# A change to a kernel

A Trainium2 kernel in raw Bass. Each change is traced through the code before it is run; then its result is given, and at the end why.

## The inputs

From the reference program:

~~~python
kernel_name = 'mk_dlrm_tower_d1_rec_r8_9929d6'
~~~

The reference program's inputs, by name, type and shape:

~~~text
dense_ctx: float32 [1024, 16]
ids: int32 [1024, 32]
tbl_0: float32 [12500, 32]
tbl_1: float32 [1250, 32]
tbl_2: float32 [125000, 32]
tbl_3: float32 [12500, 32]
tbl_4: float32 [12500, 32]
tbl_5: float32 [12500, 32]
tbl_6: float32 [1000, 32]
tbl_7: float32 [125000, 32]
tbl_8: float32 [125000, 32]
tbl_9: float32 [12500, 32]
tbl_10: float32 [1000, 32]
tbl_11: float32 [1000, 32]
tbl_12: float32 [1000, 32]
tbl_13: float32 [1000, 32]
tbl_14: float32 [1000, 32]
tbl_15: float32 [1250, 32]
tbl_16: float32 [125000, 32]
tbl_17: float32 [1250, 32]
tbl_18: float32 [1000, 32]
tbl_19: float32 [125000, 32]
tbl_20: float32 [125000, 32]
tbl_21: float32 [125000, 32]
tbl_22: float32 [1000, 32]
tbl_23: float32 [1250, 32]
tbl_24: float32 [1250, 32]
tbl_25: float32 [12500, 32]
tbl_26: float32 [1250, 32]
tbl_27: float32 [1250, 32]
tbl_28: float32 [1000, 32]
tbl_29: float32 [1000, 32]
tbl_30: float32 [1000, 32]
tbl_31: float32 [1250, 32]
W_top1: float32 [145, 512]
b_top1: float32 [512]
W_top2: float32 [512, 256]
b_top2: float32 [256]
W_top3: float32 [256, 1]
L0_rec_W0: float32 [128, 1024]
L0_rec_b0: float32 [128]
L0_rec_W1: float32 [128, 2048]
L0_rec_b1: float32 [128]
L0_rec_W2: float32 [1, 2048]
L0_rec_b2: float32 [1]
~~~

## The kernel

This version passes the check below.

~~~python
from contextlib import ExitStack
import concourse.bass as bass
from concourse import mybir
F32 = mybir.dt.float32
F32R = mybir.dt.float32r
I32 = mybir.dt.int32
ALU = mybir.AluOpType
ACT = mybir.ActivationFunctionType
AX_X = mybir.AxisListType.X
P = 128
BANK = 512
BATCH, FIELDS, DIM = 1024, 32, 32
HID = 64
CHUNK = 1024
ROWS = CHUNK // DIM
CHUNKS = BATCH * DIM // CHUNK
QUADS = P // FIELDS
PART = CHUNK // QUADS
GATHERS = PART // DIM
ROLLS = 4
H_ROLL = 16
UNROLL = 4
PAIR = 2
PAIRS0 = ROLLS // PAIR
PAIRS1 = ROLLS
RING = 3
SPLIT_RING = 2
DENSE = 16
TOP1, TOP2 = 512, 256
M1, M2 = TOP1 // P, TOP2 // P
BATCH_HALVES = BATCH // BANK
def x_shift(quad, b):
    return ROLLS * quad + b
def first0(c):
    return (c - 1) * (PAIRS0 + PAIRS1) + PAIRS0 if not isinstance(c, int) or c > 0 else 0
def first1(c):
    return c * (PAIRS0 + PAIRS1) + PAIRS0 + (0 if is_last(c) else PAIRS0)
def slot0(c):
    return first0(c) % RING if isinstance(c, int) else first0(1) % RING
def slot1(c):
    return first1(c) % RING if isinstance(c, int) else first1(1) % RING
def is_last(c):
    return isinstance(c, int) and c == CHUNKS - 1
def is_first(c):
    return isinstance(c, int) and c == 0
def not_first(c, n=1):
    return not isinstance(c, int) or c >= n
def y_partition(j):
    return FIELDS * j
assert (PAIRS0 + PAIRS1) % RING == 0 and PAIRS1 % SPLIT_RING == 0
def build_tower(nc, gather_ids, row_base, table, w0, w0_swapped, w1_whole, w1_split, w2, b0, b1, b2,
                dense_t, wt1a, wt1b, bt1, wt2, bt2, wt3, out):
    with ExitStack() as ctx:
        def sb(name, shape, dt=F32):
            return ctx.enter_context(nc.sbuf_tensor(name, shape, dt))
        def psum(name, cols):
            return ctx.enter_context(nc.psum_tensor(name, [P, cols], F32))
        def sem(name):
            return ctx.enter_context(nc.semaphore(name))
        eye_dram = nc.dram_tensor("eye_dram", [QUADS * FIELDS], F32).ap()
        x_dram = nc.dram_tensor("x_dram", [CHUNKS, 2, FIELDS, CHUNK], F32).ap()
        w0_sb = sb("w0_sb", [P, ROLLS, P])
        w16_sb = sb("w16_sb", [P, QUADS, P], F32R)
        w1_sb = sb("w1_sb", [P, PAIRS1 * PAIR, P])
        w1_hi = sb("w1_hi", [P, PAIRS1 * PAIR, P], F32R)
        w1_lo = sb("w1_lo", [P, PAIRS1 * PAIR, P], F32R)
        w2_sb = sb("w2_sb", [P, 2, P])
        b0_sb = sb("b0_sb", [P, 1])
        b1_sb = sb("b1_sb", [P, 1])
        b2_sb = sb("b2_sb", [P, 1])
        eye_row = sb("eye_row", [1, QUADS * FIELDS])
        quad_ones = sb("quad_ones", [P, FIELDS])
        wt1a_sb = sb("wt1a_sb", [P, TOP1])
        wt1b_sb = sb("wt1b_sb", [P, TOP1])
        wt2_sb = sb("wt2_sb", [P, M1, TOP2])
        wt3_sb = sb("wt3_sb", [P, M2])
        bt1_sb = sb("bt1_sb", [P, M1])
        bt2_sb = sb("bt2_sb", [P, M2])
        ids_sb = sb("ids_sb", [P, CHUNKS * GATHERS], I32)
        base_sb = sb("base_sb", [P, UNROLL * GATHERS], I32)
        rows_sb = sb("rows_sb", [P, UNROLL * GATHERS], I32)
        table_warm = sb("table_warm", [P, 1])
        gathered = sb("gathered", [P, UNROLL, PART])
        x_part16 = sb("x_part16", [P, 2, PART])
        x_base = sb("x_base", [P, 2, CHUNK])
        x_roll = sb("x_roll", [P, 2, ROLLS, CHUNK])
        h_roll = sb("h_roll", [P, 2, ROLLS, CHUNK])
        raw16 = sb("raw16", [P, PART])
        hi16 = sb("hi16", [P, PART], F32R)
        lo16 = sb("lo16", [P, PART], F32R)
        prod = sb("prod", [P, RING, PAIR, CHUNK])
        raw = sb("raw", [P, PAIR, CHUNK])
        prod_hi = sb("prod_hi", [P, SPLIT_RING, PAIR, CHUNK], F32R)
        prod_lo = sb("prod_lo", [P, SPLIT_RING, PAIR, CHUNK], F32R)
        direct = sb("direct", [P, 2, CHUNK])
        h2 = sb("h2", [P, 2, BANK])
        h2x = sb("h2x", [P, UNROLL, PART])
        z2_sb = sb("z2_sb", [P, PART])
        z2_sum = sb("z2_sum", [P, CHUNKS // UNROLL * (PART // DIM)])
        top_a = sb("top_a", [P, BATCH])
        top_b = sb("top_b", [P, BATCH])
        early = h_roll[:, 1, 0:3, :].rearrange("p a (t n) -> p (a t) n", n=P)
        w0_swap, w16_raw, w16_swap, w16_rest = [early[:, 4 * k:4 * (k + 1), :] for k in range(4)]
        w1_raw = early[:, 16:24, :]
        mlp1 = h_roll[:, 0, :, :]
        mlp1_hi = prod_hi[:, :, :, :].rearrange("p s k n -> p (s k) n")
        mlp1_lo = prod_lo[:, :, :, :].rearrange("p s k n -> p (s k) n")
        wt2_hi = w1_hi[:, :, :].rearrange("p t n -> p (t n)").rearrange("p (k n) -> p k n", n=TOP2)
        wt2_lo = w1_lo[:, :, :].rearrange("p t n -> p (t n)").rearrange("p (k n) -> p k n", n=TOP2)
        mlp2 = x_roll[:, 0, 0:M2, :]
        y_sb = direct[:, 0, 0:BANK]
        z0_ps = psum("z0_ps", CHUNK)
        z1_ps = psum("z1_ps", CHUNK)
        u_ps = psum("u_ps", PART)
        z2_ps = psum("z2_ps", PART)
        mlp_ps = psum("mlp_ps", 2 * BANK)
        mlp_banks = [t[:, k * BANK:(k + 1) * BANK] for t in (z0_ps, mlp_ps, z1_ps) for k in range(2)]
        ids_loaded = sem("ids_loaded")
        rows_made = sem("rows_made")
        gather_done = [sem(f"gather_done{u}") for u in range(UNROLL)]
        x_stored = [sem(f"x_stored{s}") for s in range(2)]
        x_base_loaded = [sem(f"x_base_loaded{s}") for s in range(2)]
        x_part16_loaded = [sem(f"x_part16_loaded{s}") for s in range(2)]
        x_roll_loaded = [[sem(f"x_roll_loaded{s}_{b}") for b in range(ROLLS)] for s in range(2)]
        w0_loaded = sem("w0_loaded")
        w1_loaded = sem("w1_loaded")
        biases_loaded = sem("biases_loaded")
        mlp_loaded = sem("mlp_loaded")
        w16_loaded = sem("w16_loaded")
        w0_ready = sem("w0_ready")
        w16_summed = sem("w16_summed")
        w16_hi_ready = sem("w16_hi_ready")
        w16_rest_ready = sem("w16_rest_ready")
        w16_rest_placed = sem("w16_rest_placed")
        w16_ready = sem("w16_ready")
        w1_hi_ready = sem("w1_hi_ready")
        w1_ready = sem("w1_ready")
        eye_zeroed = sem("eye_zeroed")
        eye_made = sem("eye_made")
        eye_stored = sem("eye_stored")
        ones_ready = sem("ones_ready")
        top_b_zeroed = sem("top_b_zeroed")
        raw16_ready = sem("raw16_ready")
        hi16_ready = sem("hi16_ready")
        lo16_ready = sem("lo16_ready")
        pairs16_used = sem("pairs16_used")
        first_tile_ready = sem("first_tile_ready")
        prod_ready = sem("prod_ready")
        prod_used = sem("prod_used")
        raw_ready = sem("raw_ready")
        hi_ready = sem("hi_ready")
        lo_ready = sem("lo_ready")
        split_used = sem("split_used")
        u_done = sem("u_done")
        z2_done = sem("z2_done")
        h1_ready = sem("h1_ready")
        h1_rolled = [[sem(f"h1_rolled{s}_{a}") for a in range(1, ROLLS)] for s in range(2)]
        direct0_ready = sem("direct0_ready")
        direct1_ready = sem("direct1_ready")
        h2_ready = sem("h2_ready")
        h2x_ready = sem("h2x_ready")
        direct_summed = sem("direct_summed")
        z2_relu = sem("z2_relu")
        z2_summed = sem("z2_summed")
        z2_row = [sem(f"z2_row{j}") for j in range(BATCH_HALVES)]
        mlp_done = sem("mlp_done")
        mlp_relu = sem("mlp_relu")
        mlp1_rounded = sem("mlp1_rounded")
        mlp1_split = sem("mlp1_split")
        wt2_hi_ready = sem("wt2_hi_ready")
        wt2_ready = sem("wt2_ready")
        y_ready = [sem(f"y_ready{j}") for j in range(BATCH_HALVES)]
        y_stored = sem("y_stored")
        def wait(eng, s, value):
            if not isinstance(value, int) or value > 0:
                eng.wait_ge(s, value)
        def settled(eng, value):
            return value if isinstance(value, int) else eng.snap(eng.to_reg(value))
        def over_chunks(eng, step):
            groups = CHUNKS // UNROLL
            for u in range(UNROLL):
                step(u, u, 0)
            with eng.Fori(1, groups - 1) as group:
                for u in range(UNROLL):
                    step(group * UNROLL + u, u, group)
            for u in range(UNROLL):
                step((groups - 1) * UNROLL + u, u, groups - 1)
        def row_of_z2(eng, j, u):
            groups = CHUNKS // UNROLL // BATCH_HALVES
            rows = PART // DIM
            sums = slice(j * groups * rows, (j + 1) * groups * rows)
            row = top_b[0:1, u * BATCH // UNROLL:(u + 1) * BATCH // UNROLL].rearrange("p (q g) -> p q g", q=QUADS)
            eng.dma_start(row[:, :, sums], z2_sum[FIELDS * u:FIELDS * u + QUADS, sums]).then_inc(z2_row[j], 16)
        def half_batch(top, j):
            cols = BATCH // (UNROLL * QUADS) // BATCH_HALVES
            return top.rearrange("p (a g) -> p a g", a=UNROLL * QUADS)[:, :, j * cols:(j + 1) * cols]
        block = ctx.enter_context(nc.Block())
        @block.gpsimd
        def _(pool):
            nc.gpsimd.memset(eye_row[:, :], 0.0).then_inc(eye_zeroed, 1)
            pool.wait_ge(eye_zeroed, 1)
            nc.gpsimd.memset(eye_row[:, 0:(QUADS - 1) * (FIELDS + 1) + 1:FIELDS + 1], 1.0).then_inc(eye_made, 1)
            pool.wait_ge(ids_loaded, 32)
            def gather_group(group):
                cols = UNROLL * GATHERS
                made = settled(pool, group + 1)
                freed = [0 if isinstance(group, int) else settled(pool, (group - 1) * UNROLL + u + 1)
                         for u in range(UNROLL)]
                for u in range(UNROLL):
                    wait(pool, gather_done[u], 16 * GATHERS * group)
                nc.gpsimd.tensor_tensor(rows_sb[:, :], ids_sb[:, bass.ds(group * cols, cols)], base_sb[:, :],
                                        ALU.add).then_inc(rows_made, 1)
                pool.wait_ge(ids_loaded, 32)
                pool.wait_ge(rows_made, made)
                for u in range(UNROLL):
                    pool.wait_ge(ids_loaded, 32)
                    wait(pool, h2x_ready, freed[u])
                    for g in range(GATHERS):
                        col = u * GATHERS + g
                        nc.gpsimd.indirect_dma_start(
                            gathered[:, u, g * DIM:(g + 1) * DIM], None, table,
                            bass.IndirectOffsetOnAxis(ap=rows_sb[:, col:col + 1], axis=0),
                        ).then_inc(gather_done[u], 16)
            gather_group(0)
            with pool.Fori(1, CHUNKS // UNROLL) as group:
                gather_group(group)
        @block.sync
        def _(sp):
            def store_x(c, u, group):
                at = c * (2 * FIELDS * CHUNK)
                sp.wait_ge(gather_done[u], (group + 1) * (16 * GATHERS))
                for copy in range(2):
                    to = bass.AP(x_dram.tensor, at + copy * (FIELDS * CHUNK),
                                 [[CHUNK, FIELDS], [PART, QUADS], [1, PART]])
                    sp.dma_start(to, gathered[:, u, :]).then_inc(x_stored[u % 2], 16)
            def load_x(c, u):
                s = u % 2
                at = c * (2 * FIELDS * CHUNK)
                reuses = not_first(c, 2)
                stored = settled(sp, 16 * (c - s + 2))
                if reuses:
                    before = settled(sp, c - 1)
                    products0_before = settled(sp, first0(c - 2) + PAIRS0)
                    products1_before = [settled(sp, first1(c - 2) + b + 1) for b in range(ROLLS)]
                sp.wait_ge(x_stored[s], stored)
                if reuses:
                    sp.wait_ge(prod_ready, products0_before)
                sp.dma_start(x_base[:, s, :], bass.AP(x_dram.tensor, at, [[CHUNK, FIELDS], [0, QUADS], [1, CHUNK]])
                             ).then_inc(x_base_loaded[s], 16)
                for b in range(ROLLS):
                    if reuses:
                        sp.wait_ge(prod_ready, products1_before[b])
                        if b == 0 and is_first(c - 2):
                            sp.wait_ge(raw_ready, 1)
                    src = bass.AP(x_dram.tensor, at + x_shift(0, b) * CHUNK,
                                  [[CHUNK, FIELDS], [x_shift(1, 0) * CHUNK, QUADS], [1, CHUNK]])
                    sp.dma_start(x_roll[:, s, b, :], src).then_inc(x_roll_loaded[s][b], 16)
                if reuses:
                    sp.wait_ge(raw16_ready, before)
                sp.dma_start(x_part16[:, s, :], bass.AP(x_dram.tensor, at + FIELDS // 2 * CHUNK,
                                                        [[CHUNK, FIELDS], [PART, QUADS], [1, PART]])
                             ).then_inc(x_part16_loaded[s], 16)
            def step(c, u, group):
                store_x(c, u, group)
                load_x(c, u)
            sp.dma_start(ids_sb[:, :], gather_ids).then_inc(ids_loaded, 16)
            sp.wait_ge(eye_made, 1)
            sp.dma_start(eye_dram.rearrange("(o n) -> o n", o=1), eye_row[:, :]).then_inc(eye_stored, 16)
            sp.wait_ge(eye_stored, 16)
            sp.dma_start(quad_ones[:, :], bass.AP(eye_dram.tensor, 0, [[0, FIELDS], [FIELDS, QUADS], [1, FIELDS]])
                         ).then_inc(ones_ready, 16)
            over_chunks(sp, step)
            sp.wait_ge(top_b_zeroed, 1)
            for j in range(BATCH_HALVES):
                sp.wait_ge(z2_summed, CHUNKS // UNROLL // BATCH_HALVES * (j + 1))
                for u in range(UNROLL):
                    if j < BATCH_HALVES - 1 or u % 2 == 1:
                        row_of_z2(sp, j, u)
        @block.vector
        def _(dve):
            nc.vector.memset(top_b[:, :], 0.0).then_inc(top_b_zeroed, 1)
            dve.wait_ge(w0_loaded, 32)
            nc.vector.tensor_tensor(w0_sb[:, :, :], w0_sb[:, :, :], w0_swap, ALU.add).then_inc(w0_ready, 1)
            dve.wait_ge(w16_loaded, 32)
            nc.vector.tensor_tensor(w16_raw, w16_raw, w16_swap, ALU.add).then_inc(w16_summed, 1)
            dve.wait_ge(w16_summed, 1)
            nc.vector.tensor_copy(w16_sb[:, :, :], w16_raw).then_inc(w16_hi_ready, 1)
            dve.wait_ge(w16_hi_ready, 1)
            nc.vector.tensor_tensor(w16_rest, w16_raw, w16_sb[:, :, :], ALU.subtract).then_inc(w16_rest_ready, 1)
            def twice(ap):
                return ap.unsqueeze(1).to_broadcast([P, PAIR, CHUNK])
            def whole(n, slot, in0, in1):
                wait(dve, prod_used, n - RING + 1)
                nc.vector.tensor_tensor(prod[:, slot % RING, :, :], in0, in1, ALU.mult).then_inc(prod_ready, 1)
            def products0(c, u, group):
                s = u % 2
                dve.wait_ge(x_base_loaded[s], (c - s + 2) * 8)
                if is_first(c):
                    dve.wait_ge(x_roll_loaded[s][0], 16)
                    nc.vector.tensor_tensor(prod[:, 0, 0, :], x_base[:, s, :], x_roll[:, s, 0, :], ALU.mult
                                            ).then_inc(first_tile_ready, 1)
                    dve.wait_ge(x_roll_loaded[s][1], 16)
                    nc.vector.tensor_tensor(prod[:, 0, 1, :], x_base[:, s, :], x_roll[:, s, 1, :], ALU.mult
                                            ).then_inc(prod_ready, 1)
                for k in range(1 if is_first(c) else 0, PAIRS0):
                    for b in range(k * PAIR, (k + 1) * PAIR):
                        dve.wait_ge(x_roll_loaded[s][b], (c - s + 2) * 8)
                    whole(first0(c) + k, slot0(c) + k, twice(x_base[:, s, :]), x_roll[:, s, k * PAIR:(k + 1) * PAIR, :])
                dve.wait_ge(gather_done[u], (group + 1) * (16 * GATHERS))
                dve.wait_ge(x_part16_loaded[s], (c - s + 2) * 8)
                wait(dve, lo16_ready, c)
                nc.vector.tensor_tensor(raw16[:, :], gathered[:, u, :], x_part16[:, s, :], ALU.mult
                                        ).then_inc(raw16_ready, 1)
            def split_rest16(c):
                dve.wait_ge(hi16_ready, c + 1)
                wait(dve, pairs16_used, c)
                nc.vector.tensor_tensor(lo16[:, :], raw16[:, :], hi16[:, :], ALU.subtract).then_inc(lo16_ready, 1)
            def split_product(c, u, b):
                s = u % 2
                if b == 0:
                    for a in range(PAIR, ROLLS):
                        dve.wait_ge(h1_rolled[s][a - 1], (c - s + 2) * 16)
                wait(dve, lo_ready, c * PAIRS1 + b)
                nc.vector.tensor_tensor(raw[:, :, :], h_roll[:, s, PAIR:2 * PAIR, :], twice(x_roll[:, s, b, :]),
                                        ALU.mult).then_inc(raw_ready, 1)
            def split_rest(c, b):
                dve.wait_ge(hi_ready, c * PAIRS1 + b + 1)
                slot = b % SPLIT_RING
                nc.vector.tensor_tensor(prod_lo[:, slot, :, :], raw[:, :, :], prod_hi[:, slot, :, :], ALU.subtract
                                        ).then_inc(lo_ready, 1)
            def layer2(c, u, group):
                dve.wait_ge(u_done, c + 1)
                wait(dve, z2_done, group)
                nc.vector.tensor_tensor(h2x[:, u, :], u_ps[:, :], gathered[:, u, :], ALU.mult).then_inc(h2x_ready, 1)
            def sum_direct(c, u, group):
                dve.wait_ge(direct0_ready, c + 1)
                dve.wait_ge(direct1_ready, c + 1)
                rows = PART // DIM
                sums = top_a[:, u * BATCH // UNROLL:(u + 1) * BATCH // UNROLL].rearrange("p (q g) -> p q g", q=QUADS)
                nc.vector.tensor_reduce(sums[:, :, bass.ds(group * rows, rows)],
                                        direct[:, u % 2, :].rearrange("p (q r d) -> p q r d", q=QUADS, d=DIM),
                                        AX_X, ALU.add).then_inc(direct_summed, 1)
            def sum_z2(group):
                dve.wait_ge(z2_relu, group + 1)
                cols = PART // DIM
                nc.vector.tensor_reduce(z2_sum[:, bass.ds(group * cols, cols)],
                                        z2_sb[:, :].rearrange("p (r d) -> p r d", d=DIM),
                                        AX_X, ALU.add).then_inc(z2_summed, 1)
            def step(c, u, group):
                s = u % 2
                if not is_last(c):
                    products0(c + 1, (u + 1) % UNROLL, group if u < UNROLL - 1 else group + 1)
                dve.wait_ge(h1_ready, 2 * (c + 1))
                dve.wait_ge(h1_rolled[s][0], (c - s + 2) * 16)
                for b in range(ROLLS):
                    split_last = b == 0 and is_first(c)
                    if not split_last:
                        split_product(c, u, b)
                    if b == 0 and not is_last(c):
                        split_rest16(c + 1)
                    whole(first1(c) + b, slot1(c) + b, h_roll[:, s, 0:PAIR, :], twice(x_roll[:, s, b, :]))
                    if split_last:
                        split_product(c, u, b)
                    if b == 1 and not_first(c):
                        sum_direct(c - 1, (u - 1) % UNROLL, group if u else group - 1)
                    split_rest(c, b)
                    if b == 1 and not_first(c):
                        layer2(c - 1, (u - 1) % UNROLL, group if u else group - 1)
                    if b == 3 and u == 1 and not_first(c, UNROLL):
                        sum_z2(group - 1)
            dve.wait_ge(w16_rest_placed, 16)
            nc.vector.tensor_copy(w16_sb[:, :, :], w16_raw).then_inc(w16_ready, 1)
            products0(0, 0, 0)
            split_rest16(0)
            dve.wait_ge(w1_loaded, 48)
            nc.vector.tensor_copy(w1_hi[:, :, :], w1_raw).then_inc(w1_hi_ready, 1)
            dve.wait_ge(w1_hi_ready, 1)
            nc.vector.tensor_tensor(w1_lo[:, :, :], w1_raw, w1_hi[:, :, :], ALU.subtract).then_inc(w1_ready, 1)
            over_chunks(dve, step)
            layer2(CHUNKS - 1, UNROLL - 1, CHUNKS // UNROLL - 1)
            sum_direct(CHUNKS - 1, UNROLL - 1, CHUNKS // UNROLL - 1)
            sum_z2(CHUNKS // UNROLL - 1)
            dve.wait_ge(mlp_loaded, 16 * 7)
            dve.wait_ge(split_used, CHUNKS * PAIRS1)
            nc.vector.tensor_copy(wt2_hi, wt2_sb[:, :, :]).then_inc(wt2_hi_ready, 1)
            dve.wait_ge(wt2_hi_ready, 1)
            nc.vector.tensor_tensor(wt2_lo, wt2_sb[:, :, :], wt2_hi, ALU.subtract).then_inc(wt2_ready, 1)
            for n in range(BATCH_HALVES * M1):
                j, m = divmod(n, M1)
                cols = slice(j * BANK, (j + 1) * BANK)
                dve.wait_ge(mlp1_rounded, n + 1)
                nc.vector.tensor_tensor(mlp1_lo[:, m, cols], mlp1[:, m, cols], mlp1_hi[:, m, cols], ALU.subtract
                                        ).then_inc(mlp1_split, 1)
            n = BATCH_HALVES * (M1 + M2) + 1
            dve.wait_ge(mlp_done, n + 1)
            p = y_partition(1)
            nc.vector.tensor_copy(y_sb[p:p + 1, :], mlp_banks[n % len(mlp_banks)][p:p + 1, :]).then_inc(y_ready[1], 1)
        @block.tensor
        def _(pe):
            def mm(*args, **kw):
                return nc.tensor.matmul(*args, **kw)
            def over_banks(ps, weights, tile, start=False, stop=False):
                for j in range(CHUNK // BANK):
                    cols = slice(j * BANK, (j + 1) * BANK)
                    last = mm(ps[:, cols], weights, tile[:, cols], start=start, stop=stop)
                return last
            def whole(ps, n, slot, weights, start=False, stop=False):
                first = isinstance(n, int) and n == 0
                pe.wait_ge(first_tile_ready if first else prod_ready, 1 if first else n + 1)
                over_banks(ps, weights[:, 0, :], prod[:, slot % RING, 0, :], start=start)
                if first:
                    pe.wait_ge(prod_ready, 1)
                return over_banks(ps, weights[:, 1, :], prod[:, slot % RING, 1, :], stop=stop).then_inc(prod_used, 1)
            def split(ps, c, b, stop=False):
                pe.wait_ge(lo_ready, c * PAIRS1 + b + 1)
                slot = b % SPLIT_RING
                for k in range(PAIR):
                    t = b * PAIR + k
                    over_banks(ps, w1_hi[:, t, :], prod_hi[:, slot, k, :])
                    over_banks(ps, w1_hi[:, t, :], prod_lo[:, slot, k, :])
                    last = over_banks(ps, w1_lo[:, t, :], prod_hi[:, slot, k, :], stop=stop and k == PAIR - 1)
                return last.then_inc(split_used, 1)
            def layer0(c, u):
                wait(pe, h1_ready, 2 * c)
                wait(pe, direct0_ready, c)
                for k in range(PAIRS0):
                    whole(z0_ps, first0(c) + k, slot0(c) + k, w0_sb[:, k * PAIR:(k + 1) * PAIR, :], start=k == 0)
            def layer0_pairs16(c):
                pe.wait_ge(lo16_ready, c + 1)
                for q in range(QUADS):
                    cols = slice(q * PART, (q + 1) * PART)
                    mm(z0_ps[:, cols], w16_sb[:, q, :], hi16[:, :], start=False, stop=False)
                    last = mm(z0_ps[:, cols], w16_sb[:, q, :], lo16[:, :], start=False,
                              stop=(q + 1) * PART % BANK == 0)
                last.then_inc(pairs16_used, 1)
            def layer2_u(c, u):
                pe.wait_ge(h2_ready, 2 * (c + 1))
                wait(pe, h2x_ready, c)
                for t in range(2):
                    last = mm(u_ps[:, :], w2_sb[:, t, :], h2[:, u % 2, t * PART:(t + 1) * PART],
                              start=t == 0, stop=t == 1)
                last.then_inc(u_done, 1)
            def layer2_sum(h2x_count, z2_relu_count):
                pe.wait_ge(h2x_ready, h2x_count)
                wait(pe, z2_relu, z2_relu_count)
                for u in range(UNROLL):
                    last = mm(z2_ps[FIELDS * u:FIELDS * (u + 1), :], quad_ones[:, :], h2x[:, u, :],
                              start=True, stop=True)
                last.then_inc(z2_done, 1)
            def step(c, u, group):
                if not is_last(c):
                    layer0(c + 1, (u + 1) % UNROLL)
                    layer0_pairs16(c + 1)
                wait(pe, h2_ready, 2 * c)
                wait(pe, direct1_ready, c)
                for b in range(ROLLS):
                    whole(z1_ps, first1(c) + b, slot1(c) + b, w1_sb[:, b * PAIR:(b + 1) * PAIR, :], start=b == 0)
                    split(z1_ps, c, b, stop=b == ROLLS - 1)
                    if b == 0 and not_first(c):
                        layer2_u(c - 1, (u - 1) % UNROLL)
                    if b == 2 and u == 0 and not_first(c):
                        layer2_sum(c, group - 1)
            pe.wait_ge(w0_ready, 1)
            layer0(0, 0)
            pe.wait_ge(w16_ready, 1)
            layer0_pairs16(0)
            pe.wait_ge(w1_ready, 1)
            pe.wait_ge(ones_ready, 16)
            over_chunks(pe, step)
            banks = len(mlp_banks)
            def free_bank(n):
                wait(pe, mlp_relu, n - banks + 1)
                return mlp_banks[n % banks]
            def top1_a(n):
                j, m = divmod(n, M1)
                mm(free_bank(n), wt1a_sb[:, m * P:(m + 1) * P], half_batch(top_a[:, :], j),
                   start=True, stop=False)
            def top1_b(n):
                j, m = divmod(n, M1)
                mm(mlp_banks[n % banks], wt1b_sb[:, m * P:(m + 1) * P], half_batch(top_b[:, :], j),
                   start=False, stop=True).then_inc(mlp_done, 1)
            pe.wait_ge(mlp_loaded, 16 * 7)
            pe.wait_ge(direct0_ready, CHUNKS)
            pe.wait_ge(h1_ready, 2 * CHUNKS)
            pe.wait_ge(direct_summed, CHUNKS // BATCH_HALVES)
            pe.wait_ge(z2_row[0], 16 * UNROLL)
            for n in range(M1):
                if n == 1:
                    layer2_u(CHUNKS - 1, UNROLL - 1)
                if n == M1 - 1:
                    layer2_sum(CHUNKS, CHUNKS // UNROLL - 1)
                top1_a(n)
                top1_b(n)
            pe.wait_ge(h2_ready, 2 * CHUNKS)
            pe.wait_ge(direct_summed, CHUNKS)
            for n in range(M1, 2 * M1):
                top1_a(n)
            pe.wait_ge(z2_row[1], 16 * UNROLL)
            for n in range(M1, 2 * M1):
                top1_b(n)
            n = BATCH_HALVES * M1
            pe.wait_ge(wt2_ready, 1)
            for j in range(BATCH_HALVES):
                cols = slice(j * BANK, (j + 1) * BANK)
                for m in range(M2):
                    to = free_bank(n)
                    outs = slice(m * P, (m + 1) * P)
                    for k in range(M1):
                        pe.wait_ge(mlp1_split, j * M1 + k + 1)
                        mm(to, wt2_hi[:, k, outs], mlp1_hi[:, k, cols], start=k == 0, stop=False)
                        mm(to, wt2_hi[:, k, outs], mlp1_lo[:, k, cols], start=False, stop=False)
                        last = mm(to, wt2_lo[:, k, outs], mlp1_hi[:, k, cols], start=False, stop=k == M1 - 1)
                    last.then_inc(mlp_done, 1)
                    n += 1
            to = [free_bank(n + j) for j in range(BATCH_HALVES)]
            for k in range(M2):
                pe.wait_ge(mlp_relu, BATCH_HALVES * M1 + (BATCH_HALVES - 1) * M2 + k + 1)
                for j in range(BATCH_HALVES):
                    p = y_partition(j)
                    last = mm(to[j][p:p + 1, :], wt3_sb[:, k:k + 1], mlp2[:, k, j * BANK:(j + 1) * BANK],
                              start=k == 0, stop=k == M2 - 1)
                    if k == M2 - 1:
                        last.then_inc(mlp_done, 1)
        @block.scalar
        def _(act):
            act.dma_start(base_sb[:, :], row_base).then_inc(ids_loaded, 16)
            act.dma_start(b0_sb[:, :], b0).then_inc(biases_loaded, 16)
            act.dma_start(w0_sb[:, :, :], w0[:, 0:ROLLS, :]).then_inc(w0_loaded, 16)
            act.dma_start(w0_swap, w0_swapped[:, 0:ROLLS, :]).then_inc(w0_loaded, 16)
            act.dma_start(w16_raw, w0[:, ROLLS:, :]).then_inc(w16_loaded, 16)
            act.dma_start(w16_swap, w0_swapped[:, ROLLS:, :]).then_inc(w16_loaded, 16)
            act.dma_start(b1_sb[:, :], b1).then_inc(biases_loaded, 16)
            act.dma_start(b2_sb[:, :], b2).then_inc(biases_loaded, 16)
            act.dma_start(w1_raw, w1_split).then_inc(w1_loaded, 16)
            act.dma_start(w1_sb[:, :, :], w1_whole).then_inc(w1_loaded, 16)
            act.dma_start(w2_sb[:, :, :], w2).then_inc(w1_loaded, 16)
            act.dma_start(wt1a_sb[:, :], wt1a).then_inc(mlp_loaded, 16)
            act.dma_start(wt1b_sb[:, :], wt1b).then_inc(mlp_loaded, 16)
            act.dma_start(wt2_sb[:, :, :], wt2).then_inc(mlp_loaded, 16)
            act.dma_start(wt3_sb[:, :], wt3).then_inc(mlp_loaded, 16)
            act.dma_start(bt1_sb[:, :], bt1).then_inc(mlp_loaded, 16)
            act.dma_start(bt2_sb[:, :], bt2).then_inc(mlp_loaded, 16)
            act.wait_ge(top_b_zeroed, 1)
            act.dma_start(top_b[1:1 + DENSE, :], dense_t).then_inc(mlp_loaded, 16)
            def relu0(c, u):
                s = u % 2
                act.wait_ge(pairs16_used, c + 1)
                if not_first(c, 2):
                    act.wait_ge(prod_ready, first1(c - 2) + PAIRS1)
                for half in range(2):
                    nc.scalar.activation(h_roll[half * HID:(half + 1) * HID, s, 0, :], z0_ps[0:HID, :], ACT.Relu,
                                         bias=b0_sb[0:HID, :]).then_inc(h1_ready, 1)
                wait(act, direct_summed, c - 1)
                nc.scalar.activation(direct[0:HID, s, :], z0_ps[HID:P, :], ACT.Relu,
                                     bias=b0_sb[HID:P, :]).then_inc(direct0_ready, 1)
                act.wait_ge(h1_ready, 2 * (c + 1))
                for a in range(1, ROLLS):
                    r = H_ROLL * a
                    act.dma_start(h_roll[0:P - r, s, a, :], h_roll[r:P, s, 0, :]).then_inc(h1_rolled[s][a - 1], 16)
                    act.dma_start(h_roll[P - r:P, s, a, :], h_roll[0:r, s, 0, :]).then_inc(h1_rolled[s][a - 1], 16)
            def relu1(c, u):
                s = u % 2
                act.wait_ge(split_used, (c + 1) * PAIRS1)
                wait(act, u_done, c - 1)
                for half in range(2):
                    nc.scalar.activation(h2[half * HID:(half + 1) * HID, s, :],
                                         z1_ps[0:HID, half * BANK:(half + 1) * BANK], ACT.Relu,
                                         bias=b1_sb[0:HID, :]).then_inc(h2_ready, 1)
                nc.scalar.activation(direct[HID:P, s, :], z1_ps[HID:P, :], ACT.Relu,
                                     bias=b1_sb[HID:P, :]).then_inc(direct1_ready, 1)
            def relu2(done, summed):
                act.wait_ge(z2_done, done)
                wait(act, z2_summed, summed)
                nc.scalar.activation(z2_sb[:, :], z2_ps[:, :], ACT.Relu, bias=b2_sb[:, :]).then_inc(z2_relu, 1)
            def round_products(c, b):
                act.wait_ge(raw_ready, c * PAIRS1 + b + 1)
                wait(act, split_used, c * PAIRS1 + b + 1 - SPLIT_RING)
                nc.scalar.copy(prod_hi[:, b % SPLIT_RING, :, :], raw[:, :, :]).then_inc(hi_ready, 1)
            def round_pairs16(c):
                act.wait_ge(raw16_ready, c + 1)
                wait(act, pairs16_used, c)
                nc.scalar.copy(hi16[:, :], raw16[:, :]).then_inc(hi16_ready, 1)
            def step(c, u, group):
                if not is_last(c):
                    round_pairs16(c + 1)
                round_products(c, 0)
                if not_first(c):
                    relu1(c - 1, (u - 1) % UNROLL)
                round_products(c, 1)
                if not is_last(c):
                    relu0(c + 1, (u + 1) % UNROLL)
                round_products(c, 2)
                round_products(c, 3)
                if u == 0 and not_first(c):
                    relu2(group, group - 1)
            act.wait_ge(biases_loaded, 48)
            nc.scalar.activation(table_warm[:, :], b0_sb[:, :], ACT.Relu)
            act.wait_ge(w16_rest_ready, 1)
            act.dma_start(w16_raw[P // 2:P, :, :], w16_rest[P // 2:P, :, :]).then_inc(w16_rest_placed, 16)
            round_pairs16(0)
            relu0(0, 0)
            over_chunks(act, step)
            relu1(CHUNKS - 1, UNROLL - 1)
            def relu_mlp(n, to, bias):
                act.wait_ge(mlp_done, n + 1)
                nc.scalar.activation(to, mlp_banks[n % len(mlp_banks)], ACT.Relu, bias=bias).then_inc(mlp_relu, 1)
            act.wait_ge(mlp_loaded, 16 * 7)
            act.wait_ge(prod_ready, first1(CHUNKS - 1) + PAIRS1)
            def round_mlp1(n):
                j, m = divmod(n, M1)
                cols = slice(j * BANK, (j + 1) * BANK)
                act.wait_ge(mlp_relu, n + 1)
                nc.scalar.copy(mlp1_hi[:, m, cols], mlp1[:, m, cols]).then_inc(mlp1_rounded, 1)
            act.wait_ge(split_used, CHUNKS * PAIRS1)
            for n in range(BATCH_HALVES * M1):
                if n == M1 // 2:
                    relu2(CHUNKS // UNROLL, CHUNKS // UNROLL - 1)
                j, m = divmod(n, M1)
                relu_mlp(n, mlp1[:, m, j * BANK:(j + 1) * BANK], bt1_sb[:, m:m + 1])
                if n == M1 // 2:
                    act.wait_ge(z2_summed, CHUNKS // UNROLL)
                    for u in range(0, UNROLL, 2):
                        row_of_z2(act, BATCH_HALVES - 1, u)
                if n > 0:
                    round_mlp1(n - 1)
            round_mlp1(BATCH_HALVES * M1 - 1)
            for j in range(BATCH_HALVES):
                for m in range(M2):
                    n = BATCH_HALVES * M1 + j * M2 + m
                    relu_mlp(n, mlp2[:, m, j * BANK:(j + 1) * BANK], bt2_sb[:, m:m + 1])
            n = BATCH_HALVES * (M1 + M2)
            act.wait_ge(mlp_done, n + 1)
            nc.scalar.copy(y_sb[0:1, :], mlp_banks[n % len(mlp_banks)][0:1, :]).then_inc(y_ready[0], 1)
            for j in range(BATCH_HALVES):
                act.wait_ge(y_ready[j], 1)
                p = y_partition(j)
                act.dma_start(half_batch(out.rearrange("b o -> o b"), j),
                              y_sb[p:p + 1, :].rearrange("p (a g) -> p a g", a=UNROLL * QUADS)).then_inc(y_stored, 16)
            act.wait_ge(y_stored, 16 * BATCH_HALVES)
def lay_out(inputs):
    import numpy as np
    a = {k: np.asarray(v) for k, v in inputs.items()}
    tables = [a[f"tbl_{f}"] for f in range(FIELDS)]
    first_row = np.cumsum([0] + [t.shape[0] for t in tables[:-1]]).astype(np.int32)
    r = np.arange(P)
    i, quad = r // QUADS, r % QUADS
    arrays = {"table": np.concatenate(tables, axis=0)}
    arrays["gather_ids"] = a["ids"].reshape(UNROLL, QUADS, CHUNKS // UNROLL, GATHERS, FIELDS).transpose(4, 1, 2, 0, 3).reshape(P, -1)
    arrays["row_base"] = np.repeat(first_row[i][:, None], UNROLL * GATHERS, axis=1)
    w0 = a["L0_rec_W0"].reshape(P, FIELDS, FIELDS)
    w0_tiles = np.zeros((P, ROLLS + QUADS, P), w0.dtype)
    w0_swapped = np.zeros_like(w0_tiles)
    for b in range(ROLLS):
        j = (i + x_shift(quad, b)) % FIELDS
        w0_tiles[:, b, :] = w0[:, i, j].T
        keep = r[i != j]
        w0_swapped[keep, b, :] = w0[:, j[keep], i[keep]].T
    low = np.arange(FIELDS // 2)
    for q in range(QUADS):
        for rows in (QUADS * low + q, QUADS * (low + FIELDS // 2) + q):
            w0_tiles[rows, ROLLS + q, :] = w0[:, low, low + FIELDS // 2].T
            w0_swapped[rows, ROLLS + q, :] = w0[:, low + FIELDS // 2, low].T
    arrays["w0"], arrays["w0_swapped"] = w0_tiles, w0_swapped
    w1 = a["L0_rec_W1"].reshape(P, HID, FIELDS)
    for name, copies in (("w1_whole", range(0, PAIR)), ("w1_split", range(PAIR, ROLLS))):
        arrays[name] = np.stack([w1[:, (r + H_ROLL * k) % HID, (i + x_shift(quad, b)) % FIELDS].T
                                 for b in range(ROLLS) for k in copies], axis=1)
    w2 = a["L0_rec_W2"].reshape(HID, FIELDS)
    w2_tiles = np.zeros((P, 2, P), w2.dtype)
    for q in range(QUADS):
        half, t = divmod(q, 2)
        w2_tiles[half * HID:(half + 1) * HID, t, q::QUADS] = w2
    arrays["w2"] = w2_tiles
    arrays["b0"], arrays["b1"] = a["L0_rec_b0"][:, None], a["L0_rec_b1"][:, None]
    arrays["b2"] = np.repeat(a["L0_rec_b2"][:, None], P, axis=0)
    arrays["dense_t"] = a["dense_ctx"].T
    arrays["wt1a"] = a["W_top1"][:P]
    arrays["wt1b"] = np.pad(a["W_top1"][P:], ((0, P - 1 - DENSE), (0, 0)))
    arrays["bt1"] = a["b_top1"].reshape(M1, P).T
    arrays["wt2"] = a["W_top2"].reshape(M1, P, TOP2).transpose(1, 0, 2)
    arrays["bt2"] = a["b_top2"].reshape(M2, P).T
    arrays["wt3"] = a["W_top3"].reshape(M2, P).T
    return {k: np.ascontiguousarray(v) for k, v in arrays.items()}
_ORDER = ["gather_ids", "row_base", "table", "w0", "w0_swapped", "w1_whole", "w1_split", "w2", "b0", "b1", "b2",
          "dense_t", "wt1a", "wt1b", "bt1", "wt2", "bt2", "wt3"]
def kernel(**inputs):
    import numpy as _np
    import concourse.bacc as _bacc
    from concourse import mybir as _mybir
    from concourse.bass_utils import run_bass_kernel_spmd as _run
    nc = _bacc.Bacc("TRN2", target_bir_lowering=False, num_devices=1)
    laid = lay_out(inputs)
    arrays, args = {}, []
    for name in _ORDER:
        arrays[f"in_{name}"] = laid[name]
        args.append(nc.dram_tensor(f"in_{name}", laid[name].shape, _mybir.dt.from_np(laid[name].dtype),
                                   kind="ExternalInput").ap())
    out = nc.dram_tensor("out_y", (BATCH, 1), _mybir.dt.from_np(_np.dtype("float32")), kind="ExternalOutput").ap()
    build_tower(nc, *args, out)
    r = _run(nc, [arrays], core_ids=[0])
    return r.results[0]["out_y"]
~~~

## The check

Each version is built for the chip and then run in the instruction-level simulator with its race detector on. The run must end, and the outputs must be finite and agree with the reference within bounds. A version can fail by a data race, a semaphore race, a deadlock, NaN or inf, wrong values, a read of memory that it has not written, or a refusal by the build. The simulator fills memory that was never written with NaN and refuses most reads of bytes that still belong to an earlier tile. The race detector takes semaphore waits and drains, with what follows from them, as order. Queue order serves between TensorE's matmuls and transposes, except in the row-tile case below; on another engine it does not order a compute instruction's write after an earlier compute instruction's read, whatever the distance. It also counts as data races, when nothing orders them, two engines on one PSUM bank and 32-partition quadrant, reads included; two matmuls from different row tiles of one tiling mode into one bank and quadrant; and two Pool instructions in which different Q7 cores both read or both write the same 16 partitions, the cores being counted from each operand's start partition. A wait on an engine's compute instruction covers its earlier compute instructions. Most reads of SBUF or PSUM bytes last written under another tensor's name are refused, padding included.

## Change 1, to the kernel above

~~~diff
--- before.py
+++ after.py
@@ -92,7 +92,7 @@
         raw = sb("raw", [P, PAIR, CHUNK])
         prod_hi = sb("prod_hi", [P, SPLIT_RING, PAIR, CHUNK], F32R)
         prod_lo = sb("prod_lo", [P, SPLIT_RING, PAIR, CHUNK], F32R)
-        direct = sb("direct", [P, 2, CHUNK])
+        direct = sb("direct", [P, UNROLL, CHUNK])
         h2 = sb("h2", [P, 2, BANK])
         h2x = sb("h2x", [P, UNROLL, PART])
         z2_sb = sb("z2_sb", [P, PART])
@@ -159,6 +159,8 @@
         direct1_ready = sem("direct1_ready")
         h2_ready = sem("h2_ready")
         h2x_ready = sem("h2x_ready")
+        direct_halved = sem("direct_halved")
+        direct_quartered = sem("direct_quartered")
         direct_summed = sem("direct_summed")
         z2_relu = sem("z2_relu")
         z2_summed = sem("z2_summed")
@@ -201,29 +203,50 @@
             pool.wait_ge(eye_zeroed, 1)
             nc.gpsimd.memset(eye_row[:, 0:(QUADS - 1) * (FIELDS + 1) + 1:FIELDS + 1], 1.0).then_inc(eye_made, 1)
             pool.wait_ge(ids_loaded, 32)
-            def gather_group(group):
+            def make_rows(group):
                 cols = UNROLL * GATHERS
-                made = settled(pool, group + 1)
-                freed = [0 if isinstance(group, int) else settled(pool, (group - 1) * UNROLL + u + 1)
-                         for u in range(UNROLL)]
                 for u in range(UNROLL):
                     wait(pool, gather_done[u], 16 * GATHERS * group)
                 nc.gpsimd.tensor_tensor(rows_sb[:, :], ids_sb[:, bass.ds(group * cols, cols)], base_sb[:, :],
                                         ALU.add).then_inc(rows_made, 1)
+            def gather(u, made, freed):
                 pool.wait_ge(ids_loaded, 32)
                 pool.wait_ge(rows_made, made)
+                wait(pool, h2x_ready, freed)
+                for g in range(GATHERS):
+                    col = u * GATHERS + g
+                    nc.gpsimd.indirect_dma_start(
+                        gathered[:, u, g * DIM:(g + 1) * DIM], None, table,
+                        bass.IndirectOffsetOnAxis(ap=rows_sb[:, col:col + 1], axis=0),
+                    ).then_inc(gather_done[u], 16)
+            def fold_direct(u, done):
+                d = direct[:, u, :]
+                pool.wait_ge(ids_loaded, 32)
+                pool.wait_ge(direct0_ready, done)
+                pool.wait_ge(direct1_ready, done)
+                nc.gpsimd.dma_start(d[:, 0:CHUNK // 2], d[:, CHUNK // 2:CHUNK], accum_op=ALU.add
+                                    ).then_inc(direct_halved, 16)
+            def fold_again(u, halved):
+                d = direct[:, u, :]
+                pool.wait_ge(ids_loaded, 32)
+                pool.wait_ge(direct_halved, halved)
+                nc.gpsimd.dma_start(d[:, 0:CHUNK // 4], d[:, CHUNK // 4:CHUNK // 2], accum_op=ALU.add
+                                    ).then_inc(direct_quartered, 16)
+            make_rows(0)
+            for u in range(UNROLL):
+                gather(u, 1, 0)
+            with pool.Fori(0, CHUNKS // UNROLL - 1) as group:
+                done = [settled(pool, group * UNROLL + u + 1) for u in range(UNROLL)]
+                halved = [settled(pool, 16 * (group * UNROLL + u + 1)) for u in range(UNROLL)]
+                made = settled(pool, group + 2)
+                make_rows(group + 1)
                 for u in range(UNROLL):
-                    pool.wait_ge(ids_loaded, 32)
-                    wait(pool, h2x_ready, freed[u])
-                    for g in range(GATHERS):
-                        col = u * GATHERS + g
-                        nc.gpsimd.indirect_dma_start(
-                            gathered[:, u, g * DIM:(g + 1) * DIM], None, table,
-                            bass.IndirectOffsetOnAxis(ap=rows_sb[:, col:col + 1], axis=0),
-                        ).then_inc(gather_done[u], 16)
-            gather_group(0)
-            with pool.Fori(1, CHUNKS // UNROLL) as group:
-                gather_group(group)
+                    fold_direct(u, done[u])
+                    fold_again(u, halved[u])
+                    gather(u, made, done[u])
+            for u in range(UNROLL - 1):
+                fold_direct(u, CHUNKS - UNROLL + u + 1)
+                fold_again(u, 16 * (CHUNKS - UNROLL + u + 1))
         @block.sync
         def _(sp):
             def store_x(c, u, group):
@@ -333,12 +356,16 @@
                 wait(dve, z2_done, group)
                 nc.vector.tensor_tensor(h2x[:, u, :], u_ps[:, :], gathered[:, u, :], ALU.mult).then_inc(h2x_ready, 1)
             def sum_direct(c, u, group):
-                dve.wait_ge(direct0_ready, c + 1)
-                dve.wait_ge(direct1_ready, c + 1)
+                if is_last(c):
+                    dve.wait_ge(direct0_ready, c + 1)
+                    dve.wait_ge(direct1_ready, c + 1)
+                else:
+                    dve.wait_ge(direct_quartered, 16 * (c + 1))
+                parts = DIM if is_last(c) else DIM // 4
                 rows = PART // DIM
                 sums = top_a[:, u * BATCH // UNROLL:(u + 1) * BATCH // UNROLL].rearrange("p (q g) -> p q g", q=QUADS)
                 nc.vector.tensor_reduce(sums[:, :, bass.ds(group * rows, rows)],
-                                        direct[:, u % 2, :].rearrange("p (q r d) -> p q r d", q=QUADS, d=DIM),
+                                        direct[:, u, 0:parts * ROWS].rearrange("p (d q r) -> p q r d", d=parts, q=QUADS),
                                         AX_X, ALU.add).then_inc(direct_summed, 1)
             def sum_z2(group):
                 dve.wait_ge(z2_relu, group + 1)
@@ -361,7 +388,7 @@
                     whole(first1(c) + b, slot1(c) + b, h_roll[:, s, 0:PAIR, :], twice(x_roll[:, s, b, :]))
                     if split_last:
                         split_product(c, u, b)
-                    if b == 1 and not_first(c):
+                    if b == 3 and not_first(c):
                         sum_direct(c - 1, (u - 1) % UNROLL, group if u else group - 1)
                     split_rest(c, b)
                     if b == 1 and not_first(c):
@@ -542,6 +569,10 @@
             act.dma_start(bt2_sb[:, :], bt2).then_inc(mlp_loaded, 16)
             act.wait_ge(top_b_zeroed, 1)
             act.dma_start(top_b[1:1 + DENSE, :], dense_t).then_inc(mlp_loaded, 16)
+            def by_row(tile):
+                return tile.rearrange("p (r d) -> p r d", d=DIM)
+            def by_dim(tile):
+                return tile.rearrange("p (d r) -> p r d", d=DIM)
             def relu0(c, u):
                 s = u % 2
                 act.wait_ge(pairs16_used, c + 1)
@@ -550,8 +581,8 @@
                 for half in range(2):
                     nc.scalar.activation(h_roll[half * HID:(half + 1) * HID, s, 0, :], z0_ps[0:HID, :], ACT.Relu,
                                          bias=b0_sb[0:HID, :]).then_inc(h1_ready, 1)
-                wait(act, direct_summed, c - 1)
-                nc.scalar.activation(direct[0:HID, s, :], z0_ps[HID:P, :], ACT.Relu,
+                wait(act, direct_summed, c - UNROLL + 1 if not_first(c, UNROLL) else 0)
+                nc.scalar.activation(by_dim(direct[0:HID, u, :]), by_row(z0_ps[HID:P, :]), ACT.Relu,
                                      bias=b0_sb[HID:P, :]).then_inc(direct0_ready, 1)
                 act.wait_ge(h1_ready, 2 * (c + 1))
                 for a in range(1, ROLLS):
@@ -566,7 +597,7 @@
                     nc.scalar.activation(h2[half * HID:(half + 1) * HID, s, :],
                                          z1_ps[0:HID, half * BANK:(half + 1) * BANK], ACT.Relu,
                                          bias=b1_sb[0:HID, :]).then_inc(h2_ready, 1)
-                nc.scalar.activation(direct[HID:P, s, :], z1_ps[HID:P, :], ACT.Relu,
+                nc.scalar.activation(by_dim(direct[HID:P, u, :]), by_row(z1_ps[HID:P, :]), ACT.Relu,
                                      bias=b1_sb[HID:P, :]).then_inc(direct1_ready, 1)
             def relu2(done, summed):
                 act.wait_ge(z2_done, done)
~~~

### Trace

1. The hunks, in order.
 - `direct` goes from `[P, 2, CHUNK]` to `[P, UNROLL, CHUNK]`.
 - Semaphores `direct_halved` and `direct_quartered` are added.
 - Pool: `gather_group` becomes `make_rows`, `gather`, `fold_direct` and `fold_again`. The loop is `Fori(0, 7)`, with a tail folding chunks 28, 29, 30.
 - DVE: `sum_direct` waits `direct_quartered` except for the last chunk, and reads `direct[:, u, 0:256]` (last chunk 1024) d-major. Its call moves from `b == 1` to `b == 3`.
 - ACT: `by_row` and `by_dim` are added. The `direct` writes use slot u, and the reuse wait becomes `c - UNROLL + 1`.

2. Space, in bytes per partition.
 - w0 and w16 take 4096; w1_sb, hi and lo 12288; w2 1024; eye_row 512; quad_ones 128. Sum 18048.
 - wt1a, wt1b and wt2 take 8192, giving 26240. ids, base and rows take 1280, giving 27520.
 - gathered 4096, x_part16 2048 and x_base 8192 give 41856. x_roll and h_roll take 65536, giving 107392.
 - raw16, hi16 and lo16 take 3072, giving 110464. prod 24576 gives 135040, raw 8192 gives 143232, prod_hi and prod_lo 32768 give 176000.
 - direct 16384 gives 192384; h2 and h2x 8192 give 200576; z2_sb and z2_sum 1280 give 201856; top_a and top_b 8192 give 210048.
 - The small tensors add 48, or about 224 if each pads to 32.
 - The Trainium skill's SBUF page leaves 224 − 16 = 208 KiB = 212992. About 2.7 KiB remains, so it fits.

3. Layout. A PSUM column is `r*32 + d`. `by_dim` sends (r, d) to `d*32 + r`, and both views iterate [32, 32]. Fold one adds columns 512:1024 (d 16..31) onto 0:512 (d 0..15). Fold two adds 256:512 (d 8..15) onto 0:256. The reduce views 256 as d=8, q=4, r=8 with d innermost, so row `q*8 + r` matches the old order. The last chunk uses d=32 over 1024 columns and is not folded. The values are the same sums in another order.

4. Legality. The folds are fp32 SBUF to SBUF with accumulate, issued from Pool; the Trainium skill's DMA page ties accumulation to that queue. Source and destination columns are disjoint, and each destination element is named once. The activation output is strided fp32 in SBUF, the input is PSUM read by ScalarE, and the reduce pattern has four dims as before.

5. Do the folds see written bytes? `fold_direct(u, done)` waits `direct0_ready` and `direct1_ready` at c+1. For c=0 that is 1 and 1, for c=13 it is 14, for c=30 it is `32-4+2+1` = 31. These cover partitions 0:64 and 64:128 of slot c%4. `fold_again` waits `direct_halved` at `16*(c+1)` before it touches 0:512. Both the read after write and the accumulate-beside-accumulate hazard are held by that full count.

6. Slot reuse. `relu0(4)`, from step 3, waits `direct_summed` ≥ 1, meaning `sum_direct(0)`, which itself waited `direct_quartered` ≥ 16. Chunk 13 waits 10, covering chunk 9, its slot's earlier user. Chunks 0..3 wait nothing and have fresh slots. `relu1(c)` follows `relu0(c)` on ACT, behind the same wait. The final `y_sb` in slot 0 comes after `direct_summed` = 32 through PE's `mlp_done`. No overwrite precedes its readers.

7. Is `direct_halved` shared by two DMAs in flight? `fold_again(c)` waits the full count before Pool can issue `fold_direct(c+1)`. Only one is in flight.

8. Is `direct_quartered` shared by two in flight? Pool never waits on it. After `fold_again(0)` comes a gather, then `fold_direct(1)`, then `fold_again(1)`. If fold 1's increments could arrive while DVE waits for 16, that wait could be met by a mixture, as the DMA page warns. Tracing backwards:
 - `fold_direct(1)` waits `direct1_ready` ≥ 2, from `relu1(1)`.
 - `relu1(1)` waits `split_used` ≥ 8.
 - PE's `split(z1_ps, 1, 3)` waits `lo_ready` ≥ 8.
 - That increment is DVE's `split_rest(1, 3)`, which stands after `sum_direct(0)` at `b == 3`.
 - `sum_direct(0)` waits `direct_quartered` ≥ 16.

 So fold 1's first increment follows the wait for fold 0. For c=13 the chain runs `direct1_ready` 15, `split_used` 60, `lo_ready` 60, `split_rest(14,3)`, `sum_direct(13)`, 224. For c=29, `fold_direct(30)` needs `direct1_ready` 31, `lo_ready` 124, `split_rest(30,3)`, `sum_direct(29)`. The position at `b == 3`, before `split_rest`, closes it.

9. Does that position create a cycle? In step c, `sum_direct(c-1)` needs `relu1(c-1)`, which ACT runs after `round_products(c, 0)`. That needs `raw_ready` 4c+1, issued at b=0, and `split_used` 4c from the previous step. Pool must also have passed the gather behind fold c-2, which needs `h2x_ready` ≥ c-1, made by `layer2(c-2)` in step c-1 at b=1. Nothing there needs `split_rest(c,3)`. `relu0(c+1)` in ACT step c waits `direct_summed` ≥ c-2, from DVE step c-2. No cycle.

10. Pool loop. At group 0, `make_rows(1)` waits `gather_done[u]` ≥ 128, the eight gathers of chunk u, before overwriting `rows_sb`, and `made` = 2. Gather u for chunk 4+u waits `h2x_ready` ≥ u+1, the old `freed` value. At group 6, `make_rows(7)` reads ids columns 224:256, the end of 256. Does a later gather starve SP? The gather for chunk 4 sits behind folds of chunk 0, which finish around step 1, while DVE needs chunk 4 in step 3. At group 6's end the gathers reach chunk 31, and the folds reach 27.

11. Totals: folds cover 0..30, so `direct_quartered` ends at 496. `sum_direct(30)` in step 31 waits 496, and `sum_direct(31)` takes the ready semaphores. PE's `direct_summed` ≥ 16 still means chunks 0..15, whose columns are half zero. In the dynamic loop `is_last(c)` is false, and `16 * (c + 1)` is arithmetic on an expression as elsewhere.

12. Weighing: the riskiest new access is the read of `direct[:, u, 0:256]` behind the shared `direct_quartered`. It is closed by `sum_direct` preceding `split_rest(c, b)` at b = 3, together with `pool.wait_ge(direct1_ready, done)`. Space is tight but fits, and the reuse counts agree. A pass is forecast, with residual risk in the builder's handling of the accumulating DMA.

Verdict before the run: it passes the check (chance of passing: 85 in 100).

### Result

The version passed the check. It also gave the right result on a Trainium2 chip.

## Why change 1 passed

A near version deadlocked:

~~~text
DeadlockException: Deadlock detected!
simulate(): machine quiescent with 46 timeline(s) still parked — deadlock:
  core 0 I-1795: parked on SemWait { wait: SyncWait { sync_type: semaphore, id: 147, ant_name: Some("lo_ready"), wait_mode: sem_ge_imm, wait_value: Some(7), wait_reg: None }, receive_overhead_ns: 29 }
  core 0 I-256: parked on SemWait { wait: SyncWait { sync_type: semaphore, id: 159, ant_name: Some("direct1_ready"), wait_mode: sem_ge_reg, wait_value: None, wait_reg: Some("Pool_Pool_tmp_1
~~~

From that version to this one (the hunks that bear on the fault; 4 others are left out):

~~~diff
--- before.py
+++ after.py
@@ -93,5 +93,5 @@
         prod_hi = sb("prod_hi", [P, SPLIT_RING, PAIR, CHUNK], F32R)
         prod_lo = sb("prod_lo", [P, SPLIT_RING, PAIR, CHUNK], F32R)
-        direct = sb("direct", [P, 2, CHUNK])
+        direct = sb("direct", [P, UNROLL, CHUNK])
         h2 = sb("h2", [P, 2, BANK])
         h2x = sb("h2x", [P, UNROLL, PART])
@@ -582,6 +582,6 @@
                     nc.scalar.activation(h_roll[half * HID:(half + 1) * HID, s, 0, :], z0_ps[0:HID, :], ACT.Relu,
                                          bias=b0_sb[0:HID, :]).then_inc(h1_ready, 1)
-                wait(act, direct_summed, c - 1)
-                nc.scalar.activation(by_dim(direct[0:HID, s, :]), by_row(z0_ps[HID:P, :]), ACT.Relu,
+                wait(act, direct_summed, c - UNROLL + 1 if not_first(c, UNROLL) else 0)
+                nc.scalar.activation(by_dim(direct[0:HID, u, :]), by_row(z0_ps[HID:P, :]), ACT.Relu,
                                      bias=b0_sb[HID:P, :]).then_inc(direct0_ready, 1)
                 act.wait_ge(h1_ready, 2 * (c + 1))
~~~

The easiest place to break is ACT's reuse wait, because `sum_direct(c - 1)` now runs at `b == 3`. In step c, ACT runs `relu0(c + 1, (u + 1) % UNROLL)` before `round_products(c, 2)`.

The near version keeps `wait(act, direct_summed, c - 1)` inside `relu0`. In ACT step 1, `relu0` for chunk 2 then needs `direct_summed` 1, which comes from `sum_direct(0)` in DVE step 1. DVE reaches that only after `split_rest(1, 2)`, which waits for `hi_ready` 7 from `round_products(1, 2)`, and that sits behind the same `relu0`. This is a closed cycle. PE's `split` for b = 2 waits for `lo_ready` 4 + 2 + 1 = 7, the value in the message. The parked Pool wait on `direct1_ready` is likely `fold_direct` for chunk 1; its register value is not printed.

This version waits for `c - UNROLL + 1`. `relu0(c + 1)` needs `direct_summed` c - 2, given by `sum_direct(c - 3)` in DVE step c - 2. Four slots in `direct` make that count sufficient for reuse.

The original two slots were safe from this cycle because `sum_direct` stood at `b == 1`, which needs from ACT only work queued before `relu0`: the rounding and `relu1(c - 1)`. The deciding order comes from the code.

The trace in hindsight. Step 9 decided it: `relu0(c+1)` in ACT step c waits for `direct_summed` c - 2, from DVE step c - 2. It ruled the cycle out in one sentence and did not show that two slots with the old wait would deadlock; step 12 ranked the shared `direct_quartered` as the larger risk. The result settles the doubt about whether the builder accepts the accumulating DMAs, and the space estimate, which leaves about 2.7 KiB. The chip run gave the right result.

To carry over. When a consumer moves later in one engine's step, recheck every reuse wait that counts it on another engine: it must not ask for a consumer that itself needs work queued behind that wait. More buffer slots help only when the wait count is relaxed with them.
